# A change to a kernel

A Trainium2 kernel in raw Bass. Each change is traced through the code before it is run; then its result is given, and at the end why.

## The inputs

From the reference program:

~~~python
kernel_name = 'mk_recurrent_d2_jaxref_r8_57fc0e'
~~~

The reference program's inputs, by name, type and shape:

~~~text
L0_attn_hidden_states: float32 [16, 512, 128]
L0_attn_q_proj_w: float32 [128, 128]
L0_attn_k_proj_w: float32 [128, 128]
L0_attn_v_proj_w: float32 [128, 128]
L0_attn_b_proj_w: float32 [4, 128]
L0_attn_q_conv_w: float32 [128, 4]
L0_attn_k_conv_w: float32 [128, 4]
L0_attn_v_conv_w: float32 [128, 4]
L0_attn_fir_short_w: float32 [4, 32, 5]
L0_attn_fir_long_w: float32 [4, 32, 64]
L0_attn_fuse_w1: float32 [128, 144]
L0_attn_fuse_b1: float32 [128]
L0_attn_fuse_w2: float32 [4, 128]
L0_attn_fuse_b2: float32 [4]
L0_attn_logit_temp: float32 [1]
L0_attn_res_scale_short: float32 [1]
L0_attn_res_scale_long: float32 [1]
L0_attn_o_norm_w: float32 [32]
L0_attn_o_proj_w: float32 [128, 128]
L0_ffn_router_w: float32 [32, 128]
L0_ffn_router_bias: float32 [32]
L0_ffn_gate_w: float32 [32, 128, 128]
L0_ffn_up_w: float32 [32, 128, 128]
L0_ffn_down_w: float32 [32, 128, 128]
L0_ffn_sgate_w: float32 [512, 128]
L0_ffn_sup_w: float32 [512, 128]
L0_ffn_sdown_w: float32 [128, 512]
L1_attn_x_r: float32 [1, 1, 128]
L1_attn_x_w: float32 [1, 1, 128]
L1_attn_x_k: float32 [1, 1, 128]
L1_attn_x_v: float32 [1, 1, 128]
L1_attn_x_a: float32 [1, 1, 128]
L1_attn_x_g: float32 [1, 1, 128]
L1_attn_W_r: float32 [128, 128]
L1_attn_W_w: float32 [128, 128]
L1_attn_W_k: float32 [128, 128]
L1_attn_W_v: float32 [128, 128]
L1_attn_W_a: float32 [128, 128]
L1_attn_W_g: float32 [128, 128]
L1_attn_W_out: float32 [128, 128]
L1_attn_b_out: float32 [128]
L1_attn_gn_w: float32 [128]
L1_attn_gn_b: float32 [128]
L1_ffn_w1_w: float32 [512, 128]
L1_ffn_w1_s: float32 [512]
L1_ffn_w2_w: float32 [512, 128]
L1_ffn_w2_s: float32 [512]
L1_ffn_h1_w: float32 [512, 512]
L1_ffn_h1_s: float32 [512]
L1_ffn_h2_w: float32 [512, 512]
L1_ffn_h2_s: float32 [512]
L1_ffn_w3_w: float32 [128, 512]
L1_ffn_w3_s: float32 [128]
~~~

## The kernel

This version passes the check below. Parts that the changes do not touch are left out, as marked.

~~~python
import numpy as np
import concourse.bass as bass
from concourse import mybir
from contextlib import ExitStack
P = 128
B, L, D = 16, 512, 128
NT = L // P
H = 4
DH = D // H
CH = 32
NCH = L // CH
HT = H * NT
E, TOPK = 32, 4
ES = 4
EA = E + ES
KS, KL, KC = 5, 64, 4
NST = 16
FF = 4
LEVELS = 5
LN_EPS, RMS_EPS, GN_EPS = 1e-5, 1e-5, 0.00064
FILL = {"start": "eeeee", "tok0": "e", "tok": "eeeee", "norm": "eeeee", "L": "ee", "L3": "eee", "A": "eee", "inv": "eeeee", "uw": "meeeem",
        "au": "eeeem", "fir": "eeeeee", "st": "eeem", "hid": "eee", "lgT": "e", "lgt": "eee", "front1": "eee", "front2": "eeeee"}
for _l in range(1, LEVELS):
    for _part, _units in (("a", "e"), ("b", "ee"), ("c", "ee"), ("d", "e")):
        FILL[f"lv{_l}{_part}"] = _units
FILL.update({'au': 'eeeee', 'fir': 'eemeee'})
for _c in range(NCH):
    FILL[f"sc{_c}a"] = "m" if _c < 15 else "e"
    FILL[f"sc{_c}b"] = "e"
UNITS = 3 * EA + 1
SCAN_TAPS = [0,0,0,0,0,1,1,7,7,7,4,4,1,3,1,1]
STEPS = 19
FILL["oT"] = "e" * (UNITS - sum(f.count("e") for f in FILL.values()))
assert sum(f.count("e") for f in FILL.values()) == UNITS
assert sum(f.count("m") for f in FILL.values()) == STEPS
DVE_LINKS = 192
COLS = {}
_at = 0
for _n, _w in (("qc", KC), ("kc", KC), ("vc", KC), ("fs", KS), ("fl", KL), ("b1", 1), ("mix", 6), ("gnw", 1), ("gnb", 1),
               ("s1", FF), ("s2", FF), ("hs1", FF), ("hs2", FF), ("temp", 1), ("rss", 1), ("rsl", 1), ("b2", 4),
               ("onorm", 1), ("rbias", E), ("bout", D), ("w3s", D), ("w2T", CH)):
    COLS[_n] = (_at, _at + _w)
    _at += _w
NCOL = _at
CONS = {}
_at = 0
for _n, _w in (("ident", P), ("bd", P), ("avg", P), ("strict", P), ("causal", P), ("eye", CH), ("lvl0", CH), ("lvlT", (LEVELS - 1) * CH)):
    CONS[_n] = (_at, _at + _w)
    _at += _w
NCON = _at
WNAMES = ["wq", "wk", "wv", "w1x", "wo", "Wr", "Ww", "Wk", "Wv", "Wa", "Wg", "Wout"]
def build(nc, x, small, cons, wsq, wrb, w1s, moe_g, moe_u, moe_d, f1, f2, h1w, h2w, w3, out):
    f32 = mybir.dt.float32
    ACT = mybir.ActivationFunctionType
    ALU = mybir.AluOpType
    X = mybir.AxisListType.X
    x_v = x.rearrange("b (t p) d -> b p t d", p=P)
    out_v = out.rearrange("b (t p) d -> b p t d", p=P)
    ctx = ExitStack()
    with ctx:
        def sb(name, shape):
            return ctx.enter_context(nc.sbuf_tensor(name, shape, f32))
        def sem(name):
            return ctx.enter_context(nc.semaphore(name))
        sm = sb("sm", [P, NCOL])
        cn = sb("cn", [P, NCON])
        wm = sb("wm", [P, len(WNAMES), D])
        wrb_sb = sb("wrb_sb", [P, E + H])
        w1s_sb = sb("w1s_sb", [NST * H, H, P])
        eg = sb("eg", [P, EA, P])
        eu = sb("eu", [P, EA, P])
        ed = sb("ed", [P, EA, P])
        f1_sb = sb("f1_sb", [P, FF, P])
        f2_sb = sb("f2_sb", [P, FF, P])
        h1_sb = sb("h1_sb", [P, FF, FF * P])
        h2_sb = sb("h2_sb", [P, FF, FF * P])
        w3_sb = sb("w3_sb", [P, FF, D])
        def col(name, j=0, w=1):
            a, b = COLS[name]
            return sm[:, a + j:a + j + w]
        def con(name):
            a, b = CONS[name]
            return cn[:, a:b]
        def weight(name):
            return wm[:, WNAMES.index(name), :]
        ident = con("ident")
        xin = sb("xin", [P, L])
        xt = sb("xt", [P, L])
        xnT = sb("xnT", [P, L])
        vs = sb("vs", [P, L])
        Xi, ks, Yi = sb("Xi", [P, HT * CH]), sb("ks", [P, L]), sb("Yi", [P, HT * CH])
        vtok, qtok, ktok = sb("vtok", [P, L]), sb("qtok", [P, L]), sb("ktok", [P, L])
        vb, kb = sb("vb", [P, L]), sb("kb", [P, L])
        WQ = sb("WQ", [P, NCH, 2 * CH])
        knT, kbT = sb("knT", [P, L]), sb("kbT", [P, L])
        LT, Tbd = sb("LT", [P, HT, P]), sb("Tbd", [P, HT, P])
        U, uadj = sb("U", [P, L]), sb("uadj", [P, L])
        Sbd = sb("Sbd", [P, P])
        fs, fl = sb("fs", [P, L]), sb("fl", [P, L])
        sg = [sb(f"sg{j}", [P, L]) for j in range(2)]
        hx = [sb(f"hx{j}", [P, L]) for j in range(2)]
        dt = sb("dt", [P, L])
        acc, accp = sb("acc", [P, L]), sb("accp", [P, L])
        x1 = sb("x1", [P, L])
        x2 = sb("x2", [P, L])
        quarter = lambda ap, c: ap[:, 4 * c:4 * c + 4, :].rearrange("p a b -> p (a b)")
        sq4 = [quarter(LT, c) for c in range(4)]
        yv, yq, yk = sq4[0], sq4[1], sq4[2]
        qs, xn, xnN, AT, dl, dq = Xi, knT, ks, Tbd, qtok, Yi
        lstok, lltok, gs = kb, vb, kbT
        hdn = [Xi, kbT, Yi, fs]
        WQf = WQ[:, :, :].rearrange("p c k -> p (c k)")
        pr = [WQf[:, 0:L], WQf[:, L:2 * L], fl[:, :], ktok[:, :]]
        o, osq, oT = U, fl, uadj
        statsT = ktok[0:NST * H, :]
        YT, ZT, auT, lgT = U, uadj, U, Xi
        xn1 = sb("xn1", [P, L])
        xn1p = sb("xn1p", [P, L + 4])
        mixd = [sb(f"mixd{j}", [P, L]) for j in range(6)]
        fh = [sb(f"fh{c}", [P, L]) for c in range(FF)]
        rg, dec, kt, al, gg, vv = (sb(n, [P, L]) for n in ("rg", "dec", "kt", "al", "gg", "vv"))
        dT, g1, g2, g2r = xn1, mixd[0:4], fh, rg
        uu, stt, mixed, cen, sqc, rvar, mg, s1 = vv, al, kt, al, vv, dec, mixd[4], mixd[5]
        bst = [sb(f"bst{j}", [P, NT, 6]) for j in range(2)]
        mv = [sb(f"mv{j}", [P, NT, 2]) for j in range(2)]
        vr = [sb(f"vr{j}", [P, NT]) for j in range(2)]
        rstd = [sb(f"rstd{j}", [P, NT]) for j in range(2)]
        lg = sb("lg", [P, NT, E])
        mx = sb("mx", [P, NT])
        sc = sb("sc", [P, NT, E + TOPK])
        ssum = sb("ssum", [P, NT])
        m8 = sb("m8", [P, NT, 8])
        m4 = sb("m4", [P, NT, 8])
        rep = sb("rep", [P, NT, E + TOPK])
        wsc = sb("wsc", [P, NT, E])
        beta = sb("beta", [P, NT, H])
        ss = sb("ss", [P, 2, HT])
        rn = sb("rn", [P, 2, HT])
        st_s, st_a, st_q = (sb(n, [P, NT, 4, H]) for n in ("st_s", "st_a", "st_q"))
        m2_c = sb("m2_c", [P, NT, 4 * H])
        stats = sb("stats", [P, NT, 4, 4, H])
        lgx = sb("lgx", [P, HT, 4])
        lmx = sb("lmx", [P, HT])
        fe = sb("fe", [P, HT, 4])
        fsum = sb("fsum", [P, HT])
        fw = sb("fw", [P, HT, 4])
        ms = sb("ms", [P, HT])
        rms = sb("rms", [P, HT])
        spare = sb("spare", [P, 2])
        unit = sb("unit", [P, 2])
        tmp1 = sb("tmp1", [P, 4])
        invt = sb("invt", [P, 1])
        b2t = sb("b2t", [P, 4])
        ps = ctx.enter_context(nc.psum_tensor("ps", [P, 8, L], f32))
        G, Ub, Db, M0, M1, C0, C1, C2 = range(8)
        def bank(b):
            return ps[:, b, :]
        def tile(ap, t):
            return ap[:, t * P:(t + 1) * P]
        def byhead(ap):
            return ap.rearrange("p (a d) -> p a d", d=DH)
        def tilehead(ap):
            return ap.rearrange("p (t h d) -> p t h d", h=H, d=DH)
        def flat(ap):
            return ap.rearrange("p t j h -> p t (j h)")
        def stat(s):
            return flat(stats[:, :, s, :, :])
        def on_vector(d):
            return d % 2 == 0
        s_w = sem("weights_loaded")
        s_moe = [sem(f"expert_weights_loaded{j}") for j in range(3)]
        s_l1 = sem("layer1_weights_loaded")
        unit_ready = sem("unit_ready")
        temp_ready, tbd_clear = sem("temp_ready"), sem("tbd_clear")
        x_loaded, x_copied, x1_ready, x2_ready, x2_stored = sem("x_loaded"), sem("x_copied"), sem("x1_ready"), sem("x2_ready"), sem("x2_stored")
        xnT_ready = sem("xnT_ready")
        vr0_ready, rstd0_ready, xn_ready, xT_ps, xnN_ready = sem("vr0_ready"), sem("rstd0_ready"), sem("xn_ready"), sem("xT_ps"), sem("xnN_ready")
        proj, tap, conv, silu = (sem(n) for n in ("proj", "tap", "conv", "silu"))
        tok_ps = {c: sem(f"tok_ps_{c}") for c in "vqk"}
        tok = {c: sem(f"tok_{c}") for c in "vqk"}
        rb_ps, rb_read, beta_ready, lgs_ready, ex_ready, wsc_ready = sem("rb_ps"), sem("rb_read"), sem("beta_ready"), sem("lgs_ready"), sem("ex_ready"), sem("wsc_ready")
        sq_ready = {c: sem(f"sq_{c}") for c in "qk"}
        ss_ready, rn_ready, qn_ready, kn_ready, kb_ready, vb_ready = (sem(n) for n in ("ss_ready", "rn_ready", "qn_ready", "kn_ready", "kb_ready", "vb_ready"))
        nT_ps = {c: sem(f"nT_ps_{c}") for c in "qkb"}
        nT = {c: sem(f"nT_{c}") for c in "qkb"}
        l_ps, lt_ready, a_ps, at_ready = sem("l_ps"), sem("lt_ready"), sem("a_ps"), sem("at_ready")
        xi_ready, tbd_ready = sem("xi_ready"), sem("tbd_ready")
        yT_ps, yT_ready, y_ps, y_ready, zT_ps, zT_ready, z_ps = (sem(n) for n in ("yT_ps", "yT_ready", "y_ps", "y_ready", "zT_ps", "zT_ready", "z_ps"))
        u_ps, wt_ps, u_ready, wt_ready, s0_ready = sem("u_ps"), sem("wt_ps"), sem("u_ready"), sem("wt_ready"), sem("s0_ready")
        ws_ps, uadj_ready, dq_ready = sem("ws_ps"), sem("uadj_ready"), sem("dq_ready")
        s_ps, s_ready = sem("s_ps"), sem("s_ready")
        auT_ps, auT_ready, au_ps, dl_ready = sem("auT_ps"), sem("auT_ready"), sem("au_ps"), sem("dl_ready")
        fir0 = sem("fir0")
        fs_ready, fl_ready, fsT_ps, flT_ps, ls_ready, ll_ready = (sem(n) for n in ("fs_ready", "fl_ready", "fsT_ps", "flT_ps", "ls_ready", "ll_ready"))
        sq4_ready = sem("sq4_ready")
        stq_ready, l2_ready, stats_ready, stT_ps, stT_ready = (sem(n) for n in ("stq_ready", "l2_ready", "stats_ready", "stT_ps", "stT_ready"))
        hid_ps, hdn_ready = sem("hid_ps"), sem("hdn_ready")
        lgT_ps, lgT_ready, lgt_ps, lgx_ready, fe_ready, fw_ready, p23_one, p23_ready, o_sum, osq_ready, ms_ready, rms_ready, on_ready, oT_ps, oT_ready, sp_ps = (
            sem(n) for n in ("lgT_ps", "lgT_ready", "lgt_ps", "lgx_ready", "fe_ready", "fw_ready", "p23_one", "p23_ready", "o_sum", "osq_ready", "ms_ready", "rms_ready", "on_ready", "oT_ps", "oT_ready", "sp_ps"))
        asum_one, gs_ready = sem("asum_one"), sem("gs_ready")
        g_ps, up_ps, d_ps, sg_ready, h_ready, dacc, dt_ready, pacc = (sem(n) for n in ("g_ps", "up_ps", "d_ps", "sg_ready", "h_ready", "dacc", "dt_ready", "pacc"))
        vr1_ready, rstd1_ready, xn1_ready, x1T_ps, x1T_ready = (sem(n) for n in ("vr1_ready", "rstd1_ready", "xn1_ready", "x1T_ps", "x1T_ready"))
        ffg_ps, ffu_ps, sgf_ready, fh_ready, h1_ps, g1_ready, h2_ps, g2_ready = (sem(n) for n in ("ffg_ps", "ffu_ps", "sgf_ready", "fh_ready", "h1_ps", "g1_ready", "h2_ps", "g2_ready"))
        mix_ready, pj_ps, pj_act = sem("mix_ready"), sem("pj_ps"), sem("pj_act")
        ak_ready, uu_ready, st_ready, mixed_ready, mu_ps, cen_ready, sqc_ready, var_ps, rvar_ready, rsd_ready, mn_ready, mg_ready, op_ps, w3_ps, g2r_ready, g2s_ready = (
            sem(n) for n in ("ak_ready", "uu_ready", "st_ready", "mixed_ready", "mu_ps", "cen_ready", "sqc_ready", "var_ps", "rvar_ready", "rsd_ready", "mn_ready", "mg_ready", "op_ps", "w3_ps", "g2r_ready", "g2s_ready"))
        sp_read, rows_ready = sem("sp_read"), sem("rows_ready")
        dve_link = sem("dve_link")
        block = ctx.enter_context(nc.Block())
        @block.sync
        def _(sp):
            xin_v = xin[:, :].rearrange("p (t d) -> p t d", d=D)
            x2_v = x2[:, :].rearrange("p (t d) -> p t d", d=D)
            sp.dma_start(xin_v, x_v[0]).then_inc(x_loaded, 16)
            for dst, src in ((sm[:, :], small), (cn[:, :], cons), (wm[:, :, :], wsq), (wrb_sb[:, :], wrb), (w1s_sb[:, :, :], w1s)):
                sp.dma_start(dst, src).then_inc(s_w, 16)
            for e0 in range(0, EA, 12):
                for dst, src in ((eg, moe_g), (eu, moe_u), (ed, moe_d)):
                    sp.dma_start(dst[:, e0:e0 + 12, :], src[:, e0:e0 + 12, :]).then_inc(s_moe[e0 // 12], 16)
            for dst, src in ((f1_sb, f1), (f2_sb, f2), (h1_sb, h1w), (h2_sb, h2w), (w3_sb, w3)):
                sp.dma_start(dst[:, :, :], src).then_inc(s_l1, 16)
# ... lines 222 to 233 left out
        def _(pe):
            mm = nc.tensor.matmul
            def transposes(b, src, done, w=P):
                for t in range(NT):
                    last = nc.tensor.transpose(ps[0:w, b, t * P:(t + 1) * P], src[:, t * w:(t + 1) * w], ident)
                last.then_inc(done, 1)
            def front_x(m):
                pe.wait_ge(xn_ready, m)
                transposes(M0, xn, xT_ps)
            def front_router(m):
                pe.wait_ge(xnN_ready, m)
                for t in range(NT):
                    last = mm(ps[:, M1, t * (E + H):(t + 1) * (E + H)], tile(xnN, t), wrb_sb[:, :], start=True, stop=True)
                last.then_inc(rb_ps, 1)
            def front_proj(m):
                pe.wait_ge(rb_read, m)
                for c, b, w in (("v", C1, "wv"), ("q", M0, "wq"), ("k", M1, "wk")):
                    mm(bank(b), weight(w), xnN[:, :], start=True, stop=True).then_inc(proj, 1)
            def layer1_step(k, i, n):
                x1T = xn1p[:, 4:4 + L]
                def hidden(b, w_sb, src, c, done):
                    for kk in range(FF):
                        last = mm(bank(b), w_sb[:, kk, c * P:(c + 1) * P], src[kk][:, :], start=(kk == 0), stop=(kk == FF - 1))
                    last.then_inc(done, 1)
# ... lines 258 to 317 left out
            with pe.Fori(0, B) as i:
# ... lines 319 to 323 left out
                def expert_unit(k):
                    e, kind = divmod(k, 3)
                    if kind == 0 and e < EA:
                        if e % 12 == 0:
                            pe.wait_ge(s_moe[e // 12], 16 * 3)
# ... lines 329 to 345 left out
                def fill(name):
                    for c in FILL[name]:
                        if c == "e":
                            expert_unit(at[c])
                        else:
                            layer1_step(at[c], i, n)
                        at[c] += 1
# ... lines 353 to 410 left out
                pe.wait_ge(wt_ready, n)
                for c in range(NCH):
                    t, g = divmod(c, NT)
                    r = slice(CH * g, CH * g + CH)
                    if c == 0:
                        pe.wait_ge(s0_ready, n)
                    else:
                        pe.wait_ge(s_ready, i * (NCH - 1) + c)
                    if c >= 2:
                        pe.wait_ge(dq_ready, i * NCH + c - 1)
                    half = slice(2 * CH * (c % 2), 2 * CH * (c % 2) + 2 * CH)
                    mm(ps[half, C0, 0:P], WQ[:, c, :], Sbd[:, :], start=True, stop=True).then_inc(ws_ps, 1)
                    fill(f"sc{c}a")
                    if c % 4 == 1:
                        h = c // 4
# ... lines 426 to 430 left out
                        last.then_inc(a_ps, 1)
                    if c < NCH - 1:
                        pe.wait_ge(uadj_ready, i * NCH + c + 1)
                        mm(ps[:, C1, 0:P], tile(ktok, t)[r, :], tile(uadj, t)[r, :], start=(c == 0), stop=True, skip_group_check=True).then_inc(s_ps, 1)
                    fill(f"sc{c}b")
                pe.wait_ge(uadj_ready, i * NCH + NCH)
                pe.wait_ge(at_ready, i * H + H)
                for h in range(H):
# ... lines 439 to 442 left out
                pe.wait_ge(fs_ready, n)
                pe.wait_ge(dq_ready, i * NCH + NCH)
                transposes(C0, fs, fsT_ps)
                pe.wait_ge(fl_ready, n)
# ... lines 447 to 451 left out
                HB = (C0, C1, C2, C0)
# ... lines 453 to 492 left out
        def _(act):
            f = nc.scalar.activation
            def front(m):
                act.wait_ge(xT_ps, m)
                f(xnN[:, :], bank(M0), ACT.Copy).then_inc(xnN_ready, 1)
            def own_xnT(m):
                act.wait_ge(xnN_ready, m)
                f(xnT[:, :], xnN[:, :], ACT.Copy).then_inc(xnT_ready, 1)
            def front_taps(m):
                for c, b, w, y in (("v", C1, "vc", yv), ("q", M0, "qc", yq), ("k", M1, "kc", yk)):
                    act.wait_ge(proj, m * 3 - 2 + "vqk".index(c))
                    f(y[:, :], bank(b), ACT.Copy, scale=col(w, KC - 1)).then_inc(tap, 1)
            def front_router(m):
                act.wait_ge(lgs_ready, m)
                f(sc[:, :, 0:E], lg[:, :, :], ACT.Exp).then_inc(ex_ready, 1)
                f(beta[:, :, :], ps[:, M1, 0:NT * (E + H)].rearrange("p (t c) -> p t c", t=NT)[:, :, E:E + H], ACT.Exp, scale=-1.0).then_inc(rb_read, 1)
            def layer1_step(k, i, n):
# ... lines 510 to 535 left out
            def layer1_rsd(n):
                act.wait_ge(rvar_ready, n)
                f(rvar[:, :], rvar[:, :], ACT.Sqrt).then_inc(rsd_ready, 1)
# ... lines 539 to 549 left out
            with act.Fori(0, B) as i:
# ... lines 551 to 555 left out
                def expert_unit(k):
                    e, kind = divmod(k, 3)
                    if kind == 0 and e < EA:
                        act.wait_ge(g_ps, ie + e + 1)
                        f(sg[e % 2][:, :], bank(G), ACT.Silu).then_inc(sg_ready, 1)
                    elif kind == 2 and e > 0 or k == UNITS - 1:
                        d = e - 1
                        if on_vector(d):
# ... lines 564 to 573 left out
                def fill(name):
                    for c in FILL[name]:
                        if c == "e":
                            expert_unit(at[c])
                        else:
                            layer1_step(at[c], i, n)
                        at[c] += 1
                def copy(dst, b, src_ready, done):
                    act.wait_ge(src_ready, n)
                    f(dst[:, 0:L], bank(b), ACT.Copy).then_inc(done, 1)
# ... lines 584 to 622 left out
                fill("uw")
                for c in range(NCH):
                    t, g = divmod(c, NT)
                    act.wait_ge(ws_ps, i * NCH + c + 1)
                    qrow = 2 * CH * (c % 2) + CH
                    f(dq[CH * g:CH * g + CH, t * P:(t + 1) * P], ps[qrow:qrow + CH, C0, 0:P], ACT.Copy).then_inc(dq_ready, 1)
                    fill(f"sc{c}a")
                    fill(f"sc{c}b")
                    if c == NCH - 2:
                        layer1_rsd(n)
                copy(auT, C2, auT_ps, auT_ready)
# ... lines 634 to 667 left out
        def _(dve):
# ... lines 669 to 671 left out
            def link(ins):
                links[0] += 1
                ins.then_inc(dve_link, 1)
                dve.wait_ge(dve_link, links[1] + links[0])
            def end_links():
                assert links[0] < DVE_LINKS, links[0]
                dve.engine_nop().then_inc(dve_link, DVE_LINKS - links[0])
                links[0] = 0
            def over(ap, shape):
                return ap.unsqueeze(2).to_broadcast(shape)
            def norm_stats(src, j, vr_ready):
                for t in range(NT):
                    last = v.bn_stats(bst[j][:, t, :], tile(src, t))
                link(last)
                v.memset(spare[:, 0:1], 0.0)
                for t in range(NT):
                    last = v.bn_aggr(mv[j][:, t, :], bst[j][:, t, :])
                link(last)
                ts(vr[j][:, :], mv[j][:, :, 1], LN_EPS, None, ALU.add).then_inc(vr_ready, 1)
            def norm_apply(src, dst, j, rstd_ready, m, done):
                dve.wait_ge(rstd_ready, m)
                for t in range(NT):
                    last = ts(tile(dst, t), tile(src, t), mv[j][:, t, 0:1], rstd[j][:, t:t + 1], ALU.subtract, ALU.mult)
                last.then_inc(done, 1)
            def front_logits(m):
                dve.wait_ge(rb_ps, m)
                lgp = ps[:, M1, 0:NT * (E + H)].rearrange("p (t c) -> p t c", t=NT)[:, :, 0:E]
                link(tt(lg[:, :, :], lgp, col("rbias", 0, E).unsqueeze(1).to_broadcast([P, NT, E]), ALU.add))
                link(v.tensor_reduce(mx[:, :], lg[:, :, :], X, ALU.max))
                tt(lg[:, :, :], lg[:, :, :], over(mx[:, :], [P, NT, E]), ALU.subtract).then_inc(lgs_ready, 1)
            CONVS = [(lag, c) for lag in range(1, KC) for c in "vqk"]
            def front_conv(m, a, units):
                if a == 0:
                    dve.wait_ge(tap, m * 3)
                for lag, c in CONVS[a * len(CONVS) // units:(a + 1) * len(CONVS) // units]:
                    b, w, y = {"v": (C1, "vc", yv), "q": (M0, "qc", yq), "k": (M1, "kc", yk)}[c]
                    ins = stt_(y[:, lag:L], ps[:, b, 0:L - lag], col(w, KC - 1 - lag), y[:, lag:L], ALU.mult, ALU.add)
                    if lag == KC - 1:
                        ins.then_inc(conv, 1)
                    elif c == "k":
                        link(ins)
            def front_topk(m):
# ... lines 714 to 716 left out
                v.reciprocal(beta[:, :, :], beta[:, :, :]).then_inc(beta_ready, 1)
                link(v.tensor_reduce(ssum[:, :], sc[:, :, 0:E], X, ALU.add))
                link(v.reciprocal(ssum[:, :], ssum[:, :]))
                link(tt(sc[:, :, 0:E], sc[:, :, 0:E], over(ssum[:, :], [P, NT, E]), ALU.mult))
                v.memset(spare[:, 1:2], 0.0)
                for t in range(NT):
                    last = v.max(m8[:, t, :], sc[:, t, 0:E])
                link(last)
                v.tensor_copy(m4[:, :, 0:TOPK], m8[:, :, 0:TOPK])
# ... lines 726 to 728 left out
                for t in range(NT):
                    last = v.match_replace(rep[:, t, :], m4[:, t, :], sc[:, t, :], -2.0)
                link(last)
                link(tt(rep[:, :, 0:E], rep[:, :, 0:E], sc[:, :, 0:E], ALU.not_equal))
                link(tt(wsc[:, :, :], rep[:, :, 0:E], sc[:, :, 0:E], ALU.mult))
                tt(wsc[:, :, :], wsc[:, :, :], over(mx[:, :], [P, NT, E]), ALU.mult).then_inc(wsc_ready, 1)
            def mix(js):
                for j in js:
                    stt_(mixd[j][:, :], dT[:, :], col("mix", j), xn1p[:, 4:4 + L], ALU.mult, ALU.add).then_inc(mix_ready, 1)
            def recip(t):
                return v.reciprocal(tile(rvar, t), tile(rvar, t))
            def layer1_groupnorm(n):
                dve.wait_ge(rsd_ready, n)
                link(tt(cen[:, :], cen[:, :], rvar[:, :], ALU.mult))
                ts(cen[:, :], cen[:, :], col("gnw"), col("gnb"), ALU.mult, ALU.add).then_inc(mn_ready, 1)
            def layer1_late(k, i, n):
                if k == 0:
                    norm_apply(x1, xn1, 1, rstd1_ready, n, xn1_ready)
                elif k == 15:
                    recip(1)
                elif k == 16:
                    recip(3).then_inc(rvar_ready, 1)
                elif 2 <= k <= 5:
                    c = k - 2
                    dve.wait_ge(sgf_ready, i * FF + c + 1)
                    dve.wait_ge(ffu_ps, i * FF + c + 1)
                    stt_(fh[c][:, :], bank(M1), col("s2", c), fh[c][:, :], ALU.mult, ALU.mult).then_inc(fh_ready, 1)
                    mix(((1,), (2, 3), (4,), (5,))[c])
            def layer1_step(k, i, n):
# ... lines 758 to 768 left out
                elif k == 13:
                    dve.wait_ge(mu_ps, n)
                    tt(cen[:, :], mixed[:, :], bank(M0), ALU.subtract).then_inc(cen_ready, 1)
                elif k == 15:
                    dve.wait_ge(var_ps, n)
                    link(ts(rvar[:, :], bank(M0), GN_EPS, None, ALU.add))
                    recip(0)
                elif k == 16:
                    recip(2)
                elif k == 17:
                    dve.wait_ge(w3_ps, n)
                    tt(g2r[:, :].rearrange(rows, d=D), bank(M1).rearrange(rows, d=D),
                       col("w3s", 0, D).unsqueeze(1).to_broadcast([P, NT, D]), ALU.mult).then_inc(g2r_ready, 1)
                elif k == 18:
                    dve.wait_ge(op_ps, n)
                    link(tt(s1[:, :].rearrange(rows, d=D), bank(M0).rearrange(rows, d=D),
                            col("bout", 0, D).unsqueeze(1).to_broadcast([P, NT, D]), ALU.add))
                    dve.wait_ge(g2s_ready, n)
                    link(tt(s1[:, :], s1[:, :], g2r[:, :], ALU.mult))
                    dve.wait_ge(x2_stored, 16 * n)
                    tt(x2[:, :], x1[:, :], s1[:, :], ALU.add).then_inc(x2_ready, 1)
            v.memset(sc[:, :, E:E + TOPK], -1.0)
            v.memset(m4[:, :, TOPK:8], -1.0)
            v.memset(xn1p[:, 0:4], 0.0)
            v.memset(spare[:, :], 0.0).then_inc(sp_read, 1)
            v.memset(x1[:, :], 0.0).then_inc(x1_ready, 1)
            v.memset(unit[:, 0:1], 0.0).then_inc(x2_stored, 32)
            v.memset(unit[:, 1:2], -0.5).then_inc(unit_ready, 1)
            dve.wait_ge(s_w, 16 * 5)
            dve.wait_ge(temp_ready, 4)
            tt(tmp1[:, 0:1], tmp1[:, 2:3], tmp1[:, 3:4], ALU.add).then_inc(temp_ready, 1)
            dve.wait_ge(temp_ready, 5)
            ts(tmp1[:, 1:2], tmp1[:, 0:1], 0.0001, None, ALU.add).then_inc(temp_ready, 1)
            dve.wait_ge(temp_ready, 6)
            v.reciprocal(invt[:, :], tmp1[:, 1:2]).then_inc(temp_ready, 1)
            dve.wait_ge(temp_ready, 7)
            ts(b2t[:, :], col("b2", 0, 4), invt[:, :], None, ALU.mult).then_inc(temp_ready, 1)
            dve.wait_ge(temp_ready, 8)
            dve.wait_ge(x_loaded, 16)
            norm_stats(xin, 0, vr0_ready)
            norm_apply(xin, xn, 0, rstd0_ready, 1, xn_ready)
            front_logits(1)
            front_conv(1, 0, 1)
            end_links()
            with dve.Fori(0, B) as i:
                n = dve.snap(i + 1)
                n2 = dve.snap(i + 2)
                ie = dve.snap(i * EA)
                iq = dve.snap(i * (EA // 2))
                links[1] = dve.snap(n * DVE_LINKS)
                at = {"e": 0, "m": 0}
                taps = [("l", j) for j in range(1, KL)]
                for j in range(1, KS):
                    taps.insert(2 * j, ("s", j))
                tap_at = [0]
                def expert_unit(k):
                    e, kind = divmod(k, 3)
                    if kind == 1 and e < EA:
                        dve.wait_ge(sg_ready, ie + e + 1)
                        dve.wait_ge(up_ps, ie + e + 1)
                        tt(hx[e % 2][:, :], bank(Ub), sg[e % 2][:, :], ALU.mult).then_inc(h_ready, 1)
                    elif kind == 2 and e > 0 or k == UNITS - 1:
                        d = e - 1
                        if not on_vector(d):
                            return
                        dve.wait_ge(d_ps, ie + d + 1)
                        if d:
                            dve.wait_ge(dacc, iq + d // 2)
                        else:
                            dve.wait_ge(wsc_ready, n)
                        for t in range(NT):
                            s = wsc[:, t, d:d + 1] if d < E else 1.0
                            if d == 0:
                                last = ts(tile(acc, t), tile(bank(Db), t), s, None, ALU.mult)
                            else:
                                last = stt_(tile(acc, t), tile(bank(Db), t), s, tile(acc, t), ALU.mult, ALU.add)
                        last.then_inc(dacc, 1)
                def fir(m):
                    for _ in range(m):
                        if tap_at[0] == len(taps):
                            return
                        kind, lag = taps[tap_at[0]]
                        y, w, last_tap, done = (fs, "fs", KS - 1, fs_ready) if kind == "s" else (fl, "fl", KL - 1, fl_ready)
                        if tap_at[0] == 0:
                            dve.wait_ge(fir0, i * 2 + 2)
                        tap_at[0] += 1
                        ins = stt_(y[:, lag:L], vs[:, 0:L - lag], col(w, last_tap - lag), y[:, lag:L], ALU.mult, ALU.add)
                        if lag == last_tap:
                            ins.then_inc(done, 1)
                        else:
                            link(ins)
                def fill(name, taps_per_unit=0.0, between=None):
                    for u, c in enumerate(FILL[name]):
                        if between is not None:
                            between(u)
                        if c == "e":
                            expert_unit(at[c])
                        else:
                            layer1_step(at[c], i, n)
                        at[c] += 1
                        fir(int((u + 1) * taps_per_unit) - int(u * taps_per_unit))
                fill("start")
                front_topk(n)
                fill("tok0")
                for j, c in enumerate("qk"):
                    dve.wait_ge(sq_ready[c], n)
                    last = v.tensor_reduce(ss[:, j, :], byhead(sq4[1 + j]), X, ALU.add)
                link(last)
                v.reciprocal(ss[:, :, :], ss[:, :, :]).then_inc(ss_ready, 1)
                fill("tok")
                for c in "qk":
                    dve.wait_ge(tok[c], n)
                dve.wait_ge(rn_ready, n)
                for j, (buf, done) in enumerate(((qtok, qn_ready), (ktok, kn_ready))):
                    tt(byhead(buf[:, :]), byhead(buf[:, :]), over(rn[:, j, :], [P, HT, DH]), ALU.mult).then_inc(done, 1)
                fill("norm", 1.0)
                def lower(h):
                    dve.wait_ge(l_ps, i * H + h + 1)
                    tt(LT[:, h * NT:(h + 1) * NT, :], bank((C0, C1, C2, C0)[h]).rearrange("p (t s) -> p t s", t=NT),
                       con("strict").unsqueeze(1).to_broadcast([P, NT, P]), ALU.mult).then_inc(lt_ready, 1)
                for h in (0, 1, 2):
                    lower(h)
                fill("L", 1.0)
                lower(3)
                chunks = "p (a j) -> p a j"
                def masked(dst, src, name, l):
                    a = CONS[name][0] + l * CH
                    return tt(dst.rearrange(chunks, j=CH), src.rearrange(chunks, j=CH),
                              cn[:, a:a + CH].unsqueeze(1).to_broadcast([P, HT, CH]), ALU.mult)
                def transposed(l, c):
                    if c >= P // CH:
                        return
                    if c == 0:
                        dve.wait_ge(xi_ready, i * LEVELS + l)
                    r = slice(CH * c, CH * c + CH)
                    v.transpose(Tbd[r, :, CH * c:CH * c + CH], Xi[r, :].rearrange(chunks, j=CH)).then_inc(tbd_ready, 1)
                dve.wait_ge(tbd_clear, 1)
                dve.wait_ge(lt_ready, i * H + H)
                def rows_of_l(c):
                    if c < P // CH:
                        r = slice(CH * c, CH * c + CH)
                        v.transpose(Yi[r, :].rearrange(chunks, j=CH), LT[r, :, CH * c:CH * c + CH]).then_inc(rows_ready, 1)
                fill("L3", 0.0, rows_of_l)
                for c in range(len(FILL["L3"]), P // CH):
                    rows_of_l(c)
                dve.wait_ge(rows_ready, (i + 1) * (P // CH))
                link(masked(Yi[:, :], Yi[:, :], "lvl0", 0))
                tt(Xi[:, :].rearrange(chunks, j=CH), con("eye").unsqueeze(1).to_broadcast([P, HT, CH]),
                   Yi[:, :].rearrange(chunks, j=CH), ALU.subtract).then_inc(xi_ready, 1)
                fill("A", 1.0)
                for l in range(1, LEVELS):
                    done = 0
                    for part in "abc":
                        fill(f"lv{l}{part}", 1.0 if part == "c" else 0.0, lambda u: transposed(l, done + u))
                        done += len(FILL[f"lv{l}{part}"])
                    for c in range(done, P // CH):
                        transposed(l, c)
                    dve.wait_ge(zT_ps, i * (LEVELS - 1) + l)
                    masked(ZT[:, :], bank(C0), "lvlT", l - 1).then_inc(zT_ready, 1)
                    fill(f"lv{l}d")
                    dve.wait_ge(z_ps, i * (LEVELS - 1) + l)
                    tt(Xi[:, :], Xi[:, :], bank(C2), ALU.subtract).then_inc(xi_ready, 1)
                fill("inv", 0.0, lambda u: u < P // CH and transposed(LEVELS, u))
                fill("uw", 0.0, lambda u: u == 2 and layer1_late(0, i, n))
                srcs = (lstok, lltok, dl, vtok)
                def branch_stat(j, kind):
                    if kind == 0:
                        if j < 2:
                            dve.wait_ge((ls_ready, ll_ready)[j], n)
                        v.tensor_reduce(st_s[:, :, j, :], tilehead(srcs[j][:, :]), X, ALU.add)
                    elif kind == 1:
                        v.tensor_reduce(st_a[:, :, j, :], tilehead(srcs[j][:, :]), X, ALU.add, apply_absolute_value=True)
                    else:
                        dve.wait_ge(sq4_ready, i * 4 + (3, 2, 0, 1).index(j) + 1)
                        v.tensor_reduce(st_q[:, :, j, :], tilehead(sq4[j]), X, ALU.add).then_inc(stq_ready, 1)
                def branch_stats(js, a, units):
                    todo = [(j, kind) for j in js for kind in range(3)]
                    for j, kind in todo[a * len(todo) // units:(a + 1) * len(todo) // units]:
                        branch_stat(j, kind)
                dve.wait_ge(u_ready, n)
                for c in range(NCH):
                    t, g = divmod(c, NT)
                    r = slice(CH * g, CH * g + CH)
                    wrow = 2 * CH * (c % 2)
                    dve.wait_ge(ws_ps, i * NCH + c + 1)
                    tt(tile(uadj, t)[r, :], tile(U, t)[r, :], ps[wrow:wrow + CH, C0, 0:P], ALU.subtract).then_inc(uadj_ready, 1)
                    fill(f"sc{c}a", SCAN_TAPS[c])
                    if c < NCH - 1:
                        dve.wait_ge(s_ps, i * (NCH - 1) + c + 1)
                        tt(Sbd[:, :], ps[:, C1, 0:P], con("bd"), ALU.mult).then_inc(s_ready, 1)
                    if FILL[f"sc{c}a"] == "m" and c < NCH - 1:
                        layer1_late(at["m"] - 1, i, n)
                    if c % 4 == 1:
                        h = c // 4
                        dve.wait_ge(a_ps, i * H + h + 1)
                        tt(AT[:, h * NT:(h + 1) * NT, :], bank(C2).rearrange("p (t s) -> p t s", t=NT),
                           con("causal").unsqueeze(1).to_broadcast([P, NT, P]), ALU.mult).then_inc(at_ready, 1)
                    fill(f"sc{c}b", 0.0 if c < 3 else 1.0)
                    if c == 7:
                        branch_stats((3,), 0, 1)
                    if c == 14:
                        norm_apply(xin, xn, 0, rstd0_ready, n2, xn_ready)
                    if c == 8:
                        dve.wait_ge(x_loaded, 16 * n2)
                        norm_stats(xin, 0, vr0_ready)
                layer1_groupnorm(n)
                fir(len(taps))
                dve.wait_ge(au_ps, n)
                dve.wait_ge(dq_ready, i * NCH + NCH)
                tt(dl[:, :], bank(C2), dq[:, :], ALU.add).then_inc(dl_ready, 1)
                dve.wait_ge(dl_ready, n)
                units = len(FILL["au"]) + len(FILL["fir"])
                fill("au", 0.0, lambda u: branch_stats((2, 0, 1), u, units))
                fill("fir", 0.0, lambda u: branch_stats((2, 0, 1), u + len(FILL["au"]), units))
                dve.wait_ge(stq_ready, i * 4 + 4)
                link(ts(stat(0), flat(st_s[:, :, :, :]), 1.0 / DH, None, ALU.mult))
                link(tt(m2_c[:, :, :], stat(0), stat(0), ALU.mult))
                stt_(stat(1), flat(st_q[:, :, :, :]), 1.0 / DH, m2_c[:, :, :], ALU.mult, ALU.subtract)
                ts(stat(2), flat(st_a[:, :, :, :]), 1.0 / DH, None, ALU.mult).then_inc(stats_ready, 1)
                fill("st")
                fill("hid")
                fill("lgT")
                front_logits(n2)
                dve.wait_ge(lgt_ps, n)
                link(stt_(lgx[:, :, :], bank(C2).rearrange("p (a k) -> p a k", k=CH)[:, :, 0:4], invt[:, :],
                          b2t[:, :].unsqueeze(1).to_broadcast([P, HT, 4]), ALU.mult, ALU.add))
                link(v.tensor_reduce(lmx[:, :], lgx[:, :, :], X, ALU.max))
                tt(lgx[:, :, :], lgx[:, :, :], over(lmx[:, :], [P, HT, 4]), ALU.subtract).then_inc(lgx_ready, 1)
                fill("lgt")
                dve.wait_ge(fe_ready, n)
                link(v.tensor_reduce(fsum[:, :], fe[:, :, :], X, ALU.add))
                link(v.reciprocal(fsum[:, :], fsum[:, :]))
                link(tt(fw[:, :, :], fe[:, :, :], over(fsum[:, :], [P, HT, 4]), ALU.mult))
                ts(fw[:, :, 0], fw[:, :, 0], col("rss"), None, ALU.add)
                ts(fw[:, :, 1], fw[:, :, 1], col("rsl"), None, ALU.add).then_inc(fw_ready, 1)
                dve.wait_ge(fw_ready, n)
                for j in (0, 1):
                    last = tt(byhead(pr[j]), byhead(srcs[j][:, :]), over(fw[:, :, j], [P, HT, DH]), ALU.mult)
                link(last)
                link(tt(o[:, :], pr[0], pr[1], ALU.add))
                dve.wait_ge(p23_ready, n)
                tt(o[:, :], o[:, :], pr[2], ALU.add).then_inc(o_sum, 1)
                fill("front1")
                early = len(FILL["front2"])
                conv_units = early + len(FILL["oT"])
                dve.wait_ge(osq_ready, n)
                link(v.tensor_reduce(ms[:, :], byhead(osq[:, :]), X, ALU.add))
                ts(ms[:, :], ms[:, :], 1.0 / DH, RMS_EPS, ALU.mult, ALU.add).then_inc(ms_ready, 1)
                fill("front2", 0.0, lambda u: front_conv(n2, u, conv_units))
                dve.wait_ge(rms_ready, n)
                tt(byhead(o[:, :]), byhead(o[:, :]), over(rms[:, :], [P, HT, DH]), ALU.mult).then_inc(on_ready, 1)
                fill("oT", 0.0, lambda u: front_conv(n2, early + u, conv_units))
                dve.wait_ge(sp_ps, n)
                dve.wait_ge(gs_ready, n)
                tt(x1[:, :], bank(C2), gs[:, :], ALU.mult).then_inc(sp_read, 1)
                end_links()
            links[1] = (B + 1) * DVE_LINKS
            for k in range(STEPS):
                layer1_step(k, B, B + 1)
                layer1_late(k, B, B + 1)
                if k == 16:
                    layer1_groupnorm(B + 1)
        @block.gpsimd
        def _(pool):
            g = nc.gpsimd
            tt = g.tensor_tensor
            g.memset(Tbd[:, :, :], 0.0).then_inc(tbd_clear, 1)
            def rsqrt(dst, src):
                return tt(dst, src, unit[:, 1:2].to_broadcast(list(dst.shape)), ALU.pow)
            def layer1_step(k, i, n):
                if k == 0:
                    pool.wait_ge(vr1_ready, n)
                    rsqrt(rstd[1][:, :], vr[1][:, :]).then_inc(rstd1_ready, 1)
                elif k == 9:
                    pool.wait_ge(pj_act, i * 6 + 5)
                    tt(kt[:, :], al[:, :], kt[:, :], ALU.mult).then_inc(ak_ready, 1)
                    pool.wait_ge(ak_ready, n)
                    tt(uu[:, :], kt[:, :], vv[:, :], ALU.mult).then_inc(uu_ready, 1)
                elif k == 11:
                    pool.wait_ge(st_ready, n)
                    tt(mixed[:, :], rg[:, :], stt[:, :], ALU.mult).then_inc(mixed_ready, 1)
            def layer1_gate(i, n):
                pool.wait_ge(mn_ready, n)
                pool.wait_ge(pj_act, i * 6 + 6)
                tt(mg[:, :], cen[:, :], gg[:, :], ALU.mult).then_inc(mg_ready, 1)
            pool.wait_ge(s_w, 16 * 5)
            pool.wait_ge(unit_ready, 1)
            pool.wait_ge(vr0_ready, 1)
            rsqrt(rstd[0][:, :], vr[0][:, :]).then_inc(rstd0_ready, 1)
            with pool.Fori(0, B) as i:
                n = pool.snap(i + 1)
                n2 = pool.snap(i + 2)
                iq = pool.snap(i * (EA // 2))
                at = {"e": 0, "m": 0}
                def expert_unit(k):
                    e, kind = divmod(k, 3)
                    if kind == 2 and e > 0 or k == UNITS - 1:
                        d = e - 1
                        if on_vector(d):
                            return
                        if d < EA - 1:
                            pool.wait_ge(dt_ready, iq + d // 2 + 1)
                        if d == 1:
                            tt(accp[:, :], dt[:, :], unit[:, 0:1].to_broadcast([P, L]), ALU.add).then_inc(pacc, 1)
                        else:
                            pool.wait_ge(pacc, iq + d // 2)
                            if d == EA - 1:
                                pool.wait_ge(dacc, iq + EA // 2)
                                tt(accp[:, :], accp[:, :], acc[:, :], ALU.add).then_inc(asum_one, 1)
                                pool.wait_ge(asum_one, n)
                                pool.wait_ge(dt_ready, iq + EA // 2)
                            last = tt(accp[:, :], accp[:, :], dt[:, :], ALU.add)
                            last.then_inc(pacc, 1)
                def fill(name):
                    for c in FILL[name]:
                        if c == "e":
                            expert_unit(at[c])
                        else:
                            layer1_step(at[c], i, n)
                        at[c] += 1
                def per_head(dst, src, scale, done):
                    tt(byhead(dst[:, :]), byhead(src[:, :]), scale.unsqueeze(2).to_broadcast([P, HT, DH]), ALU.mult).then_inc(done, 1)
                betas = beta[:, :, :].rearrange("p t h -> p (t h)")
                fill("start")
                pool.wait_ge(beta_ready, n)
                pool.wait_ge(tok["v"], n)
                per_head(vb, vtok, betas, vb_ready)
                fill("tok0")
                fill("tok")
                pool.wait_ge(kn_ready, n)
                per_head(kb, ktok, betas, kb_ready)
                g.memset(Sbd[:, :], 0.0).then_inc(s0_ready, 1)
                for name in ["norm", "L", "L3", "A"] + [f"lv{l}{part}" for l in range(1, LEVELS) for part in "abcd"] + ["inv"]:
                    fill(name)
                squares = lambda j, src: tt(sq4[j], src[:, :], src[:, :], ALU.mult).then_inc(sq4_ready, 1)
                pool.wait_ge(yT_ps, (i + 1) * (LEVELS - 1))
                squares(3, vtok)
                fill("uw")
                for c in range(NCH):
                    fill(f"sc{c}a")
                    fill(f"sc{c}b")
                    if c == 12:
                        pool.wait_ge(vr0_ready, n2)
                        rsqrt(rstd[0][:, :], vr[0][:, :]).then_inc(rstd0_ready, 1)
                layer1_gate(i, n)
                for j, src, ready in ((2, dl, dl_ready), (0, lstok, ls_ready), (1, lltok, ll_ready)):
                    pool.wait_ge(ready, n)
                    squares(j, src)
                fill("au")
                fill("fir")
                fill("st")
                fill("hid")
                fill("lgT")
                fill("lgt")
                pool.wait_ge(fw_ready, n)
                for j, src in ((2, dl), (3, vtok)):
                    last = tt(byhead(pr[j]), byhead(src[:, :]), fw[:, :, j].unsqueeze(2).to_broadcast([P, HT, DH]), ALU.mult)
                last.then_inc(p23_one, 1)
                pool.wait_ge(p23_one, n)
                tt(pr[2], pr[2], pr[3], ALU.add).then_inc(p23_ready, 1)
                pool.wait_ge(o_sum, n)
                tt(osq[:, :], o[:, :], o[:, :], ALU.mult).then_inc(osq_ready, 1)
                fill("front1")
                pool.wait_ge(ms_ready, n)
                rsqrt(rms[:, :], ms[:, :]).then_inc(rms_ready, 1)
                fill("front2")
                fill("oT")
                pool.wait_ge(sp_read, n2)
                pool.wait_ge(x_copied, n)
                tt(x1[:, :], x1[:, :], xt[:, :], ALU.add).then_inc(x1_ready, 1)
            for k in range(STEPS):
                layer1_step(k, B, B + 1)
                if k == 16:
                    layer1_gate(B, B + 1)
def constants():
    p = np.arange(P)
    same = p[:, None] // CH == p[None, :] // CH
    c = np.zeros((P, NCON), np.float32)
    def put(name, a):
        c[:, CONS[name][0]:CONS[name][1]] = a
    put("ident", np.eye(P))
# ... lines 1150 to 1159 left out
def kernel(**inputs):
# ... lines 1161 to 1164 left out
    def rows(vec, n=P):
        return np.broadcast_to(vec.reshape(1, -1), (n, vec.size))
    small = np.zeros((P, NCOL), np.float32)
    for name, val in (("qc", l0("q_conv_w")), ("kc", l0("k_conv_w")), ("vc", l0("v_conv_w")), ("fs", l0("fir_short_w").reshape(D, KS)),
# ... lines 1169 to 1174 left out
                      ("b2", rows(l0("fuse_b2"))), ("onorm", np.tile(l0("o_norm_w"), H).reshape(D, 1)), ("rbias", rows(ff0("router_bias"))),
# ... lines 1176 to 1200 left out
    args = [nc.dram_tensor(k, v.shape, mybir.dt.float32, kind="ExternalInput").ap() for k, v in arrays.items()]
    args.append(nc.dram_tensor("out", (B, L, D), mybir.dt.float32, kind="ExternalOutput").ap())
# ... lines 1203 to 1206 left out
~~~

## The check

Each version is built for the chip and then run in the instruction-level simulator with its race detector on. The run must end, and the outputs must be finite and agree with the reference within bounds. A version can fail by a data race, a semaphore race, a deadlock, NaN or inf, wrong values, a read of memory that it has not written, or a refusal by the build. The simulator fills memory that was never written with NaN and refuses most reads of bytes that still belong to an earlier tile. The race detector takes semaphore waits and drains, with what follows from them, as order. Queue order serves between TensorE's matmuls and transposes, except in the row-tile case below; on another engine it does not order a compute instruction's write after an earlier compute instruction's read, whatever the distance. It also counts as data races, when nothing orders them, two engines on one PSUM bank and 32-partition quadrant, reads included; two matmuls from different row tiles of one tiling mode into one bank and quadrant; and two Pool instructions in which different Q7 cores both read or both write the same 16 partitions, the cores being counted from each operand's start partition. A wait on an engine's compute instruction covers its earlier compute instructions. Most reads of SBUF or PSUM bytes last written under another tensor's name are refused, padding included.

## Change 1, to the kernel above

~~~diff
--- before.py
+++ after.py
@@ -27,8 +27,9 @@
 for _c in range(NCH):
     FILL[f"sc{_c}a"] = "m" if _c < 15 else "e"
     FILL[f"sc{_c}b"] = "e"
+FILL.update({"sc14a":"me"})
 UNITS = 3 * EA + 1
-SCAN_TAPS = [0,0,0,0,0,1,1,7,7,7,4,4,1,3,1,1]
+SCAN_TAPS = [0,0,0,0,0,1,1,7,5,7,4,3,1,3,3,1]
 STEPS = 19
 FILL["oT"] = "e" * (UNITS - sum(f.count("e") for f in FILL.values()))
 assert sum(f.count("e") for f in FILL.values()) == UNITS
~~~

### Trace

1. Hunk, line 1: `FILL.update({"sc14a":"me"})` turns the one-unit slot `sc14a` into a layer-1 step followed by an expert unit, on every engine that calls `fill`. It comes before `FILL["oT"]` is sized. Hunk, line 2: `SCAN_TAPS` entries 8, 11 and 14 go 7→5, 4→3 and 1→3. This moves FIR taps on `fs`/`fl`, the `dve_link` counts, and `fs_ready`/`fl_ready`.

2. Unit totals. UNITS = 3*36+1 = 109. Outside `oT` the "e" count was 61 (named slots) + 24 (levels) + 16 (`sc*b`) + 1 (`sc15a`) = 102, so `oT` had 7. It is now 103 and 6. The "m" count is 2 (`uw`) + 15 + 1 (`fir`) + 1 (`st`) = 19 = STEPS. Both asserts hold.

3. Which expert unit moves? Before the scan 57 units are done; `sc0b`..`sc13b` bring 14 more, so `sc14a` gets k = 71: e=23, kind 2, d=22, a vector accumulation. DVE waits `d_ps >= ie+23` and `dacc >= iq+11`. The unit order is the same on each engine, and k=71 previously ran in `sc14b`. `sc14b` now takes k=72 (e=24, kind 0), for which PE waits `s_moe[2] >= 48`; three DMAs of 16 supply that. The parts of PE's and ACT's `expert_unit` left out are not guessed at.

4. Could the taps break? There are 63+4 = 67. Before the scan: 5+2+3+8 = 18. With b-slots from c=3, the counts are 20 after c=4, 22, 24, 32 after c=7, 38 after c=8, 46, 51, 55 after c=11, 57, 61 after c=13. At c=14 the rate 3 applies to two units, `int((u+1)*3)-int(u*3)` = 3 each, giving 67. The later calls return on `tap_at[0] == len(taps)`. Each non-final tap is closed by `link(ins)`, whose wait covers the next read-modify-write of `fl` or `fs`. The number of links from taps stays 65, and `end_links` pads the rest. `fl_ready` only comes earlier. No fault here.

5. The slot string is also read as a condition. DVE's scan has `if FILL[f"sc{c}a"] == "m" and c < NCH - 1: layer1_late(at["m"] - 1, i, n)`. Which late step belongs to c=14? `uw` uses steps 0 and 1, so `sc{c}a` runs step c+2. At c=0 that is k=2 and `layer1_late(2)` still runs. At c=7 it is k=9, which does nothing late. At c=13 it is k=15 and `recip(1)` runs. At c=14 it is k=16, but the string is "me", so the comparison with "m" is false and `layer1_late(16)` is skipped.

6. What is lost: `recip(3).then_inc(rvar_ready, 1)`. Step 16 itself only does `recip(2)`, without an increment, and step 15 does the link, `recip(0)` and late `recip(1)`, also without one. Does anything else raise `rvar_ready`? The printed lines show only this increment; the omitted DVE branches precede k=13 and are not guessed at. The epilogue calls `layer1_late(k, B, B + 1)` unconditionally, but it lies after the loop.

7. Who waits? ACT, after the fills of c = NCH-2 = 14, calls `layer1_rsd(n)`: `act.wait_ge(rvar_ready, n)`. In trip i=0, n=1 and the semaphore is 0. ACT stops there, before `rsd_ready` and before the `dq` copy of c=15.

8. Can DVE get past this to the epilogue's increment? After the scan `layer1_groupnorm(n)` does `dve.wait_ge(rsd_ready, n)`, with `rsd_ready` at 0 since ACT's Sqrt never issues. DVE cannot leave trip 0. Pool stops at `mn_ready` in `layer1_gate`; PE, at the latest, at `dq_ready >= 16`. The cycle is ACT on DVE's missing increment, DVE on ACT.

9. Could a race come earlier? The untouched reciprocal tile 3 would matter only after the Sqrt, which is never reached. `recip(2)` touches another tile than the earlier ones and follows the linked `ts` on `rvar`. The moved accumulation keeps its `d_ps` and `dacc` waits. No new operand or allocation appears, so the build has nothing new to refuse.

10. Weighing: the missing increment is certain on every schedule in the first trip, and it precedes any wrong value from an unreciprocated `rvar` tile. The forecast is a hang in trip 0, with ACT on `rvar_ready` and DVE on `rsd_ready`.

Verdict before the run: it deadlocks (chance of passing: 2 in 100).

### Result

The version deadlocked.

~~~text
DeadlockException: Deadlock detected!
simulate(): machine quiescent with 31 timeline(s) still parked — deadlock:
  core 0 I-1047: parked on SemWait { wait: SyncWait { sync_type: semaphore, id: 169, ant_name: Some("dq_ready"), wait_mode: sem_ge_reg, wait_value: None, wait_reg: Some("PE_tmp_1025") }, receive_overhead_ns: 29 }
  core 0 I-1781: parked on SemWait { wait: SyncWait { sync_type: semaphore, id: 241, ant_name: Some("rvar_ready"), wait_mode: sem_ge_reg, wait_value: None, wait_reg: Some("Activation_tmp_1431") }, receive_overhead_ns: 8 }
  core 0 I-2914: parked on SemWait { wait: SyncWait { sync_type: semaphore, id: 242, ant_name: Some("rsd_ready"), wait_mode: sem_ge_reg, wait_value: None, wait_reg: Some("DVE_tmp_2056") }, receive_overhead_ns: 7 }
~~~

## Trying a fix

Steps 5 to 7 of the trace found this fault. In the message, ACT is parked on `rvar_ready`, DVE on `rsd_ready` and PE on `dq_ready`, which fits the skipped `layer1_late(16)`. A membership test on the slot string restores its increment and keeps "me".

~~~diff
--- before.py
+++ after.py
@@ -958,5 +958,5 @@
                         dve.wait_ge(s_ps, i * (NCH - 1) + c + 1)
                         tt(Sbd[:, :], ps[:, C1, 0:P], con("bd"), ALU.mult).then_inc(s_ready, 1)
-                    if FILL[f"sc{c}a"] == "m" and c < NCH - 1:
+                    if "m" in FILL[f"sc{c}a"] and c < NCH - 1:
                         layer1_late(at["m"] - 1, i, n)
                     if c % 4 == 1:
~~~

At c=14 `at["m"] - 1` is 16 even after the added "e", so `recip(3)` runs and raises `rvar_ready` once per trip, after `recip(0)`, `recip(1)` and `recip(2)`. The other slots keep their calls. What remains is a second fault hidden by the hang: expert unit 71 or its neighbours may meet a left-out wait, or the moved taps may change an order. The printed waits and the count of 67 taps speak against that. Chance of passing: 90 in 100.

The patched version passed the check.

The run confirms that the deadlock is gone and that no second fault lay behind it in the check; the patched version was not run on a chip. The patch cures the fault: the skipped late step runs again, and the moved expert unit and taps stay, so nothing is given up. No other printed line compares a whole slot string. The tries' numbers agree with the printed lines.

## Why change 1 failed

The rule comes from the code: a wait whose increment is on no reachable path never ends. Before the change each slot `sc0a` to `sc14a` held exactly "m", so the equality and the presence of a layer-1 step meant the same thing. The Trainium skill page "Debugging Trainium Hangs" names unsatisfiable semaphore waits as a cause of hangs, so a chip would stall too (not run).

The trace in hindsight. The forecast was right, by the true cause. Step 5 decided it, and steps 6 to 8 follow the lost increment to the parked waits.

The recounts hold: 109 units, 102 then 103 outside `oT`, k=71 in `sc14a`, 67 taps placed by c=14, 65 linked.

Step 9 is false in "would matter only after the Sqrt": `f(rvar[:, :], rvar[:, :], ACT.Sqrt)` itself reads tile 3, so it is the first reader. That read never occurs, and the finding stands. Step 1 is false about `fs`: its four taps have indices 2, 4, 6 and 8 in `taps`, and 18 taps are placed before the scan, so neither they nor `fs_ready` move. Step 8 probably names the wrong wait for Pool: in `sc15b` (k=74, d=23) Pool waits for `dt_ready` >= 12 before it can reach `layer1_gate`, and that increment very likely comes from ACT's own unit 74, which lies behind its stop; ACT's lines for it are left out. The deadlock cycle does not rest on either point. Steps 3 and 6 note left-out branches without guessing. The pass of the patched version settles the doubt about the moved taps and expert units in the simulator.

To carry over. When a schedule string gains a character, search for every place that compares the whole string, and check that the step it guards, with its semaphore increment, still runs for the new value.
